# A change to a kernel

A Trainium2 kernel in raw Bass. Each change is traced through the code before it is run; then its result is given, and at the end why.

## The inputs

From the reference program:

~~~python
kernel_name = 'mk_vit_tower_d1_tok_img768_r4_afa6cb'
~~~

The reference program's inputs, by name, type and shape:

~~~text
x: float32 [8, 3, 128, 128]
L0_tok_ln_gamma: float32 [3840]
L0_tok_ln_beta: float32 [3840]
L0_tok_w: float32 [3840, 192]
L0_tok_b: float32 [192]
L0_attn_qkv_w: float32 [576, 192]
L0_attn_qkv_b: float32 [576]
L0_attn_out_w: float32 [192, 192]
L0_attn_out_b: float32 [192]
L0_ffn_router_w: float32 [8, 192]
L0_ffn_w1: float32 [8, 192, 768]
L0_ffn_b1: float32 [8, 768]
L0_ffn_w2: float32 [8, 768, 192]
L0_ffn_b2: float32 [8, 192]
~~~

## The kernel

This version passes the check below. Parts that the changes do not touch are left out, as marked.

~~~python
from contextlib import ExitStack
import concourse.bass as bass
from concourse import mybir
F32 = mybir.dt.float32
F32R = mybir.dt.float32r
U32 = mybir.dt.uint32
ALU = mybir.AluOpType
ACT = mybir.ActivationFunctionType
AX_X = mybir.AxisListType.X
P = 128
PATCH = 16
LN_EPS = 1e-5
# ... lines 13 to 15 left out
def vit_tower(nc, x, tok_gamma, tok_beta, tok_w, tok_b, qkv_w, qkv_b, out_w, out_b,
              router_w, w1, b1, w2, b2, out):
    B, C, IMG, _ = x.shape
    D = tok_w.shape[1]
    E, _, F = w1.shape
    GRID = IMG // PATCH
    S = GRID * GRID
    T = B * S
# ... lines 24 to 28 left out
    QR = PATCH // 2
    REM = D - P
    FC = F // P
    SPAN = 3 * D + D + E
# ... lines 33 to 39 left out
    PARTS = 2
    assert (D, HD, S, T, E, F) == (192, 16, 64, 512, 8, 768)
    with ExitStack() as ctx:
        def sb(name, shape, dt=F32):
            return ctx.enter_context(nc.sbuf_tensor(name, shape, dt))
        def sem(name):
            return ctx.enter_context(nc.semaphore(name))
        ps = ctx.enter_context(nc.psum_tensor("ps", [P, 8, 512], F32))
# ... lines 48 to 87 left out
        halo = sb("halo", [P, 4 * T])
        x_halo = halo[:, 0:2 * T].rearrange("p (k t) -> p k t", k=2)
        sq_halo = halo[:, 2 * T:].rearrange("p (k t) -> p k t", k=2)
# ... lines 91 to 99 left out
        outb_row = sb("outb_row", [P, D])
        st4 = sb("st4", [P, 6, TT])
        h_raw = sb("h", [P, TT * D])
        h = h_raw[:, :].rearrange("p (t d) -> p t d", t=TT)
        pick = h_raw[:, 0:2 * HALO].rearrange("p (k n) -> p k n", k=2)
        t_a = sb("t_a", [P, TT, D])
        beta_part = t_a[:, 0]
        raw = sb("raw", [P, 9 * 2 * P])
        wraw = raw[0:WROWS, :].rearrange("p (n d) -> p n d", n=9)
        wat = sb("wat", [P, 3, SPAN], F32R)
        b1raw = sb("b1raw", [E * FC, P])
        b1t = sb("b1t", [P, E * FC])
        bqk = sb("bqk", [P, 4])
        bias_v = sb("bias_v", [P, 2])
        const_row = sb("const_row", [P, D])
        bn = sb("bn", [P, 2, TT, 6])
        mv = sb("mv", [P, 2, TT, 2])
        ve = sb("ve", [P, 2, TT])
        rs = sb("rs", [P, 2, TT])
        norm = sb("norm", [P, TT * 2 * P])
        n1 = n2 = norm[:, :].rearrange("p (t n) -> p t n", t=TT)
        tiles = [a.rearrange("p (w q x) -> p w q x", w=GRID, q=QR)
                 for a in (stage0[:, 0:TT * 2 * P], stage0[:, TT * 2 * P:2 * TT * 2 * P], norm[:, :])]
        nt = sb("nt", [P, 4, T], F32R)
        G, TG = 2, 2 * P
# ... lines 125 to 130 stand in the diff
        qt = sq[:, 0, :, :]
        kbd_a = sq[:, 1, 1, :].rearrange("p (i g k) -> p i g k", i=G, g=8)
        near_t = sq[:, 1, 0, :].rearrange("p (g t) -> p g t", g=G)
        sq_part = sq[:, 2, 1, :]
        b2_rows = sq[:, 0:2].rearrange("p a b t -> p (a b t)")[:, 0:E * D]
        kbd_b = sq[:, 2, 0, 0:B * 4 * NK].rearrange("p (i g k) -> p i g k", i=G, g=4)
        NS = NK + 2
        sc = sb("sc", [P, TT, HEADS, NS])
        pr = sb("pr", [P, TT, HEADS, NS])
        mx = sb("mx", [P, TT, HEADS])
        den = sb("den", [P, TT, HEADS])
        rden = sb("rden", [P, TT, HEADS])
        ao = merge[:, 0:TT * 2 * P].rearrange("p (t n) -> p t n", t=TT)
        aot = big_r[:, 0:4 * T].rearrange("p (k t) -> p k t", k=4)
        h2 = merge[:, TT * 2 * P:TT * (2 * P + D)].rearrange("p (t n) -> p t n", t=TT)
        acc = h2
        n2t = big_r[:, 4 * T:8 * T].rearrange("p (k t) -> p k t", k=4)
        g_hi = big_r[:, 8 * T:12 * T].rearrange("p (k t) -> p k t", k=4)
        g_lo = big_r[:, 12 * T:16 * T].rearrange("p (k t) -> p k t", k=4)
        NG = 4
        gf = early[:, STAGE:STAGE + NG * T].rearrange("p (k t) -> p k t", k=NG)
        lg = sb("lg", [P, TT, E])
        top = sb("top", [P, TT, 8])
        topi = sb("topi", [P, TT, 8], U32)
        topf = sb("topf", [P, TT, 8])
        oh = sb("oh", [P, 2, TT, E])
        gs = sb("gs", [P, 4, TT])
        gates = sb("gates", [P, TT, E])
        lgt = halo[0:E, T:2 * T]
        d_gb, d_halo_w, d_tokb, d_rows, d_small, d_bqk, d_out = (
            sem(n) for n in ("d_gb", "d_halo_w", "d_tokb", "d_rows", "d_small", "d_bqk", "d_out"))
        d_img = [sem(f"d_img{c}") for c in range(C)]
        d_wsh = [[sem(f"d_wsh{half}_{s}") for s in range(SHIFTS)] for half in range(2)]
        d_stage = [sem("d_stage0"), sem("d_stage1")]
        s_first_cols = sem("s_first_cols")
        d_prev = [sem(f"d_prev{t}") for t in range(TT)]
        c_edge, c_pick, c_halo0, c_gath0, c_pool, c_band, c_shiftm, c_ones, c_mask, c_euler = (
            sem(n) for n in ("c_edge", "c_pick", "c_halo0", "c_gath0", "c_pool", "c_band", "c_shiftm", "c_ones",
                             "c_mask", "c_euler"))
        s_gbps, s_gb0, s_gb, s_picked, s_m, s_mw, s_gather = (
            sem(n) for n in ("s_gbps", "s_gb0", "s_gb", "s_picked", "s_m", "s_mw", "s_gather"))
        s_tile = [sem(f"s_tile{c}") for c in range(C)]
        s_xt, s_xhi, s_xlo, s_xsq = (sem(n) for n in ("s_xt", "s_xhi", "s_xlo", "s_xsq"))
# ... lines 174 to 180 stand in the diff
        s_t1, s_t2, s_h = (sem(n) for n in ("s_t1", "s_t2", "s_h"))
        s_bn, s_mv, s_ve, s_rs, s_n, s_ndup = (sem(n) for n in ("s_bn", "s_mv", "s_ve", "s_rs", "s_n", "s_ndup"))
        s_nt, s_nhi, s_nlo = (sem(n) for n in ("s_nt", "s_nhi", "s_nlo"))
        s_qt, s_qtsb, s_kt, s_kbd = (sem(n) for n in ("s_qt", "s_qtsb", "s_kt", "s_kbd"))
        s_vps, s_vbd, s_tok, s_vtok = (sem(n) for n in ("s_vps", "s_vbd", "s_tok", "s_vtok"))
        s_mask, s_maskx, s_prod, s_nearps, s_nearsb, s_sps, s_mx, s_sub, s_exp, s_rden = (
            sem(n) for n in ("s_mask", "s_maskx", "s_prod", "s_nearps", "s_nearsb", "s_sps", "s_mx", "s_sub", "s_exp", "s_rden"))
        s_ptps, s_pt, s_pv, s_nvp, s_nv, s_pvn, s_ao, s_aodup = (
            sem(n) for n in ("s_ptps", "s_pt", "s_pv", "s_nvp", "s_nv", "s_pvn", "s_ao", "s_aodup"))
        s_vbias, s_row, s_hrow, s_at, s_ahi, s_alo, s_op, s_h2 = (
            sem(n) for n in ("s_vbias", "s_row", "s_hrow", "s_at", "s_ahi", "s_alo", "s_op", "s_h2"))
        s_n2t, s_n2hi, s_n2lo = (sem(n) for n in ("s_n2t", "s_n2hi", "s_n2lo"))
        s_rl, s_rlsb, s_rt, s_gsub, s_gexp, s_gtop, s_gidx, s_gate = (
            sem(n) for n in ("s_rl", "s_rlsb", "s_rt", "s_gsub", "s_gexp", "s_gtop", "s_gidx", "s_gate"))
        d_b2, s_b2add = (sem(n) for n in ("d_b2", "s_b2add"))
        s_mm1, s_gelu, s_ghi, s_glo, s_mm2 = (sem(n) for n in ("s_mm1", "s_gelu", "s_ghi", "s_glo", "s_mm2"))
        s_w1hi, s_w2hi, s_w1m, s_w1lo, s_w2lo = (
            sem(n) for n in ("s_w1hi", "s_w2hi", "s_w1m", "s_w1lo", "s_w2lo"))
        s_evl, s_acc, s_dve = (sem(n) for n in ("s_evl", "s_acc", "s_dve"))
# ... lines 200 to 206 stand in the diff
        RB, VBB, RTB = 7, 3, 6
        EARLY = 3
        IDLE = 2
        LAG = 3
        HPB = [0, 1, 2, 3]
        AB = [4, 5, 6, 7]
        MERGES = [(0, c, s) for s in range(SHIFTS) for c in (0, 1)]
        MERGES += [(0, 2, s) for s in range(SHIFTS)]
        MERGES += [(1, c, s) for s in range(1, SHIFTS) for c in (0, 1)]
        MERGES += ["halo 0", (1, 2, 1), "halo 1", (1, 2, 2), (1, 2, 3), (1, 2, 4)]
        def merged(half, c, s=SHIFTS - 1):
            return MERGES.index((half, c, s)) + 1
        WGROUPS = [(0, 0, 4, 0), (1, 0, 4, 0), (0, 4, 4, 384), (1, 4, 4, 384)]
        XGROUPS = 2 * C
        OFF = [0, 1, -1, PATCH, -PATCH]
        def pieces(first, last):
            cut = first + (last - first) // 16 * 16
            return [(first, cut)] + [(cut, last)] * (cut < last)
        def loads_of(half, s):
            lo = half * P + OFF[s]
            return 16 * len(pieces(max(0, lo), min(2 * P, lo + P)))
        def gather_halo(k):
            px = img.rearrange("p c q (w x) -> p w c q x", x=PATCH)
            q_edge = QR - 1 if k == 0 else 0
            nc.gpsimd.tensor_copy(halo_g[:, k, 1:GRID, 0:3 * QR].rearrange("p w (c q) -> p w c q", c=C),
# ... lines 232 to 242 left out
        def split_low_w1(pool, e, slot):
            st, ws = staged[slot], wsplit[slot]
            pool.wait_ge(s_w1hi, e * 2 + 1)
            nc.gpsimd.tensor_tensor(ws[:, W1L:W1L + F], st[:, 0:F], ws[:, W1H:W1H + F].bitcast(F32),
                                    ALU.subtract).then_inc(s_w1m, 1)
            pool.wait_ge(s_w1m, e + 1)
            pool.wait_ge(s_w1hi, e * 2 + 2)
            nc.gpsimd.tensor_tensor(ws[REM:P, W1R:W1R + F], st[REM:P, F:2 * F],
                                    ws[REM:P, W1R:W1R + F].bitcast(F32), ALU.subtract).then_inc(s_w1lo, 1)
            pool.wait_ge(s_w1lo, e + 1)
        def split_low_w2(pool, e, slot):
# ... lines 254 to 257 left out
            nc.gpsimd.tensor_tensor(w2v[:, :, 0:D], st[:, 2 * F:].rearrange("p (c n) -> p c n", c=FC),
                                    w2v[:, :, D:].bitcast(F32), ALU.subtract).then_inc(s_w2lo, 1)
        def copy(o, a):
            return nc.scalar.activation(o, a, ACT.Copy)
        def split_high(slot, part):
            st, ws = staged[slot], wsplit[slot]
            if part < 2:
                to = (W1H, W1R)[part]
                copy(ws[:, to:to + F], st[:, part * F:(part + 1) * F]).then_inc(s_w1hi, 1)
            else:
                c = slice((part - 2) * FC // 2, (part - 1) * FC // 2)
                copy(ws[:, W2S:].rearrange("p (c n) -> p c n", c=FC)[:, c, D:],
                     st[:, 2 * F:].rearrange("p (c n) -> p c n", c=FC)[:, c]).then_inc(s_w2hi, 1)
        def small_dmas(sp):
# ... lines 272 to 278 left out
            for n, (o, m) in enumerate(((0, P), (P, REM), (D, P), (D + P, REM))):
                sp.dma_start(bqk[0:m, n:n + 1], qkv_b[o:o + m].unsqueeze(1),
                             allow_slow_non_contiguous=True).then_inc(d_bqk, 16)
            for rows, n, o in ((slice(0, P), 0, 2 * D), (slice(0, REM), 1, 2 * D + P), (slice(REM, P), 1, 2 * D + P)):
                sp.dma_start(bias_v[rows, n:n + 1], qkv_b[o:o + rows.stop - rows.start].unsqueeze(1),
# ... lines 284 to 302 left out
        def load_expert(sp, e, slot):
# ... lines 304 to 306 left out
            for half in range(2):
                sp.dma_start(st[half * REM:half * REM + REM, F:2 * F],
# ... lines 309 to 313 left out
        def _(sp):
            wv = tok_w.rearrange("(p k) e -> p (k e)", k=SHIFTS * C)
            for c in range(C):
                for part in range(PARTS):
                    rows = QR // PARTS
                    sp.dma_start(early[:, (c * PARTS + part) * rows * IMG:(c * PARTS + part + 1) * rows * IMG],
                                 x[:, c].rearrange("b (r p q) w -> p r b (q w)", p=PARTS, q=rows)[part])\
# ... lines 321 to 362 left out
        def _(pool):
# ... lines 364 to 432 left out
            then(nc.gpsimd.memset(tri[:], 0.0))
            then(nc.gpsimd.affine_select(out=tri[:], in_=tri[:], compare_op=ALU.is_ge, fill=NEG,
                                         base=0, pattern=[[-1, NK], [1, 8]], channel_multiplier=0))
            then(nc.gpsimd.tensor_tensor(tri_p[:], tri[:],
                                         group8[:, :].unsqueeze(1).broadcast_to([P, NK, 8]), ALU.mult))
            then(nc.gpsimd.memset(near[:], 0.0))
            then(nc.gpsimd.affine_select(out=near[:], in_=near[:], compare_op=ALU.not_equal, fill=NEG,
                                         base=0, pattern=[[-1, 2], [-8, 16]], channel_multiplier=1))
            then(nc.gpsimd.affine_select(out=near[:, 1], in_=near[:, 1], compare_op=ALU.not_equal, fill=NEG,
                                         base=0, pattern=[[-S, 16]], channel_multiplier=1))
            for e in range(E):
                nc.gpsimd.memset(iota_e[:, e:e + 1], float(e)).then_inc(c_mask, 1)
            pool.wait_ge(s_wlo, 2 * C + 1)
            pool.wait_ge(s_beta, 1)
            nc.gpsimd.memset(vv[0:1, :, 1], 0.0).then_inc(s_first_cols, 1)
            nc.gpsimd.memset(qk_prod[:, :, 1, :, 0:1], 0.0).then_inc(s_first_cols, 1)
            def rstd(which, g):
                pool.wait_ge(s_ve, which * G + g + 1)
                nc.gpsimd.tensor_tensor(rs[:, which, 2 * g:2 * g + 2], ve[:, which, 2 * g:2 * g + 2],
                                        neg_half[:, 0:2], ALU.pow).then_inc(s_rs, 1)
            pool.wait_ge(c_ones, 3)
            for g in range(G):
                ts = slice(2 * g, 2 * g + 2)
                pool.wait_ge(s_stat, g + 1)
# ... lines 457 to 462 stand in the diff
            split_low_w2(pool, 0, 0)
            pool.wait_ge(s_n, TT)
            pool.wait_ge(s_row, 1)
            nc.gpsimd.tensor_tensor(h[:, :, :], h[:, :, :], const_row[:, :].unsqueeze(1).broadcast_to([P, TT, D]),
                                    ALU.add).then_inc(s_hrow, 1)
            def near_values(g):
                ts = slice(2 * g, 2 * g + 2)
                pool.wait_ge(s_exp, g + 1)
                for s in range(2):
                    nc.gpsimd.tensor_tensor(part_sum[g][:, s].rearrange("p t (g d) -> p t g d", d=HD),
                                            vv[:, ts, s].rearrange("p t (g d) -> p t g d", d=HD),
                                            pr[:, ts, :, NK + s].unsqueeze(3).broadcast_to([P, 2, HEADS, HD]),
                                            ALU.mult).then_inc(s_nvp, 1)
                pool.wait_ge(s_nvp, 2 * g + 2)
                nc.gpsimd.tensor_tensor(part_sum[g][:, 0], part_sum[g][:, 0], part_sum[g][:, 1],
                                        ALU.add).then_inc(s_nv, 1)
            for g in range(G):
                pool.wait_ge(s_vtok, 2 * g + 2)
                for t in (2 * g, 2 * g + 1):
                    pool.wait_ge(d_prev[t], 16 * len(pieces(1, P)))
                near_values(g)
            pool.wait_ge(s_nv, G)
            rstd(1, 0)
            rstd(1, 1)
# ... lines 487 to 497 left out
        def _(act):
# ... lines 499 to 504 left out
            copy(gb[:, :, 0].rearrange("p h (k c) -> p h k c", c=C), gb_nat[:, :, :, 0:C]).then_inc(s_gb0, 1)
            for g in range(XGROUPS):
                c, wh = g // 2, g % 2
                act.wait_ge(s_xt, g + 1)
                src = ps[:, XB[g], :].rearrange("p (w y k b) -> p k b y w", w=4, k=2, b=B)
                for out_t, s_done in ((xh, s_xhi), (sq, s_xsq)):
                    if out_t is xh:
                        dst = xh[:, c:2 * C:C, :]
                    else:
                        dst = sq[:, c]
                    dst = dst.rearrange("p k (b y w) -> p k b y w", b=B, w=GRID)[:, :, :, :, 4 * wh:4 * wh + 4]
                    nc.scalar.activation(dst, src, ACT.Copy if out_t is xh else ACT.Square).then_inc(s_done, 1)
            for k in range(2):
                for wh in range(2):
                    act.wait_ge(s_ht, 2 * k + wh + 1)
                    src = ps[:, HB[2 * k + wh], :].rearrange("p (w y h b) -> p h b y w", w=4, b=B, h=2)
                    dst = x_halo[:, k].rearrange("p (b y w) -> p b y w", b=B, y=GRID)[:, :, :, 4 * wh:4 * wh + 4]
                    copy(dst[0:64], src[0:64, k]).then_inc(s_hcopy, 1)
                    to, of = ((1, 0), (0, 1))[k]
                    rows = GRID - 1
                    copy(dst[64:HALO, :, to:to + rows], src[64:HALO, 1 - k, :, of:of + rows]).then_inc(s_hcopy, 1)
            def merged_high(half, c):
                act.wait_ge(s_merge, merged(half, c))
                copy(wlmh[:, half * C + c, HIGH0:], w_sum[:, half, c]).then_inc(s_whi, 1)
            def small_high(n):
                rem, _, _, col = WGROUPS[n]
# ... lines 531 to 536 stand in the diff
            merged_high(0, 0)
            merged_high(0, 1)
            act.wait_ge(d_wsh[1][0], loads_of(1, 0))
            for c in range(C):
                nc.scalar.activation(w_sum[:, 1, c], wsh[:, 0, 1, c * D:(c + 1) * D], ACT.Copy,
                                     scale=gb[:, 1, 0, c:c + 1]).then_inc(s_scaled, 1)
            act.wait_ge(s_hcopy, 8)
            act.wait_ge(s_hedge, 2)
            nc.scalar.activation(sq_halo[0:HALO], x_halo[0:HALO], ACT.Square).then_inc(s_hsq, 1)
            merged_high(0, 2)
            copy(xh[0:HALO, 2 * C:NX], x_halo[0:HALO]).then_inc(s_hhi, 1)
            act.wait_ge(c_ones, 3)
            copy(wlmh[0:HALO, 2 * C:NX, D:D + 2],
                 ones_f[0:HALO, 0:4].rearrange("p (k n) -> p k n", k=2)).then_inc(s_mw, 1)
            merged_high(1, 0)
            merged_high(1, 1)
            act.wait_ge(d_small, 16 * SMALL_DMAS)
            copy(wraw[:, 0:8, D:], wraw[:, 0:8, P:D]).then_inc(s_wdup, 1)
            copy(wraw[0:E, 8, D:], wraw[0:E, 8, P:D]).then_inc(s_wdup, 1)
            act.wait_ge(s_sumsq, 1)
            copy(sq_part, ps[:, SQB, :]).then_inc(s_sqpart, 1)
            act.wait_ge(s_merge, MERGES.index("halo 1") + 1)
            copy(wlmh[0:HALO, 2 * C:NX, HIGH0:], wm_halo[0:HALO]).then_inc(s_whi, 1)
# ... lines 560 to 566 stand in the diff
            copy(u_bias[:], ps[:, BETAB, 0:2 * D].rearrange("p (k n) -> p k n", k=2)).then_inc(s_bias, 1)
            nc.scalar.activation(st4[:, 1], ps[:, BETAB, 400:400 + 2 * TT:2], ACT.Copy,
# ... lines 569 to 574 stand in the diff
            small_high(3)
            copy(b1t[:], ps[:, WB[3], 400:400 + E * FC]).then_inc(s_wathi, 1)
            def high_parts(g, ps_ready, banks, dst, done):
                act.wait_ge(ps_ready, g + 1)
                copy(dst[:, 0:4:2, g * TG:(g + 1) * TG],
                     ps[:, banks[g], :].rearrange("p (k t) -> p k t", k=2)).then_inc(done, 1)
            def transposed_q(g):
                cols = slice(g * TG, (g + 1) * TG)
                act.wait_ge(s_qt, g + 1)
                nc.scalar.activation(qt[:, 0, cols], ps[:, QB[g], 0:TG], ACT.Identity,
                                     bias=bqk[:, 0:1]).then_inc(s_qtsb, 1)
                nc.scalar.activation(qt[0:REM, 1, cols], ps[0:REM, QB[g], TG:2 * TG], ACT.Identity,
                                     bias=bqk[0:REM, 1:2]).then_inc(s_qtsb, 1)
            def values(g):
                act.wait_ge(s_tok, 2 * g + 2)
                copy(vv[:, 2 * g:2 * g + 2, 0], ps[:, VB[g], 0:2 * D].rearrange("p (t n) -> p t n", t=2)).then_inc(s_vtok, 2)
            def near_rows(g):
                act.wait_ge(s_nearps, g + 1)
                copy(near_t[:, g], ps[:, NB[g], 0:TG]).then_inc(s_nearsb, 1)
            def exponentials(g):
                act.wait_ge(s_sub, g + 1)
                nc.scalar.activation(pr[:, 2 * g:2 * g + 2], sc[:, 2 * g:2 * g + 2], ACT.Exp,
                                     scale=float(HD) ** -0.5).then_inc(s_exp, 1)
            def transposed_p(g):
                act.wait_ge(s_ptps, g + 1)
                copy(ptsb[:, g * TG:(g + 1) * TG], ps[0:PROWS, PTB[g], 0:TG]).then_inc(s_pt, 1)
            def last_columns_again(which, g, dst):
                for t in (2 * g, 2 * g + 1):
                    act.wait_ge(s_n, which * TT + t + 1)
                    copy(dst[:, t, D:], dst[:, t, P:D]).then_inc(s_ndup, 1)
# ... lines 605 to 627 left out
            for g in range(G):
                act.wait_ge(s_ao, g + 1)
                copy(ao[:, 2 * g:2 * g + 2, D:], ao[:, 2 * g:2 * g + 2, P:D]).then_inc(s_aodup, 1)
# ... lines 631 to 635 left out
            def pair(i, last, first=False):
                for j in range(2 * FC):
# ... lines 638 to 642 left out
                    copy(g_hi[:, j % NG], gf[:, j % NG]).then_inc(s_ghi, 1)
# ... lines 644 to 654 left out
        def _(pe):
# ... lines 656 to 665 left out
            def warm(count):
                for _ in range(count):
# ... lines 668 to 701 left out
            def rows(ch):
                return slice(0, P if ch < 2 * C else HALO)
            ORDER = (0, 1, 2, 3, 4, 6, 7, 5)
            def embed(ch, t):
                tok = slice(t * P, (t + 1) * P)
                nc.tensor.matmul(ps[:, EMB0 + t, 0:LMH], xh[rows(ch), ch, tok], wlmh[rows(ch), ch, :],
                                 start=(ch == ORDER[0]), stop=False)
                return nc.tensor.matmul(ps[:, EMB0 + t, D:LMH], xl[rows(ch), ch, tok], wlmh[rows(ch), ch, D:],
# ... lines 710 to 717 left out
            def small_transposes(n):
                rem, r0, nr, _ = WGROUPS[n]
                for r in range(nr):
                    mm = nc.tensor.transpose(ps[:, WB[n], r * WROWS:(r + 1) * WROWS],
                                             wraw[:, r0 + r, rem * P:(rem + 1) * P], ident[0:WROWS, 0:WROWS])
                if r0:
                    mm = nc.tensor.transpose(ps[:, WB[n], 384:384 + E], wraw[0:E, 8, rem * P:(rem + 1) * P],
                                             ident[0:E, 0:E])
                if n == 3:
                    mm = nc.tensor.transpose(ps[:, WB[n], 400:400 + E * FC], b1raw[:], ident[0:E * FC, 0:E * FC])
                mm.then_inc(s_watps, 1)
# ... lines 729 to 744 left out
            pe.wait_ge(s_mw, 1)
            pe.wait_ge(s_xhi, 4)
            pe.wait_ge(s_xlo, 4)
            chunk(0)
            chunk(1)
            beta_products(1, (2, 3, 4))
            pe.wait_ge(s_xhi, XGROUPS)
            pe.wait_ge(s_xlo, XGROUPS)
            chunk(2)
            pe.wait_ge(s_m, 1)
            pe.wait_ge(s_xsq, XGROUPS)
            pe.wait_ge(s_hsq, 1)
            for n in range(NX):
                tile = slice(n % 4 * 32, n % 4 * 32 + 32)
                if n < 2 * C:
                    c, half = n % C, n // C
                    mm = nc.tensor.matmul(ps[tile, SQB, :], mcol[:, half, 0:1].broadcast_to([P, 32]), sq[:, c, half],
                                          start=(n < 4), stop=(n >= 4))
                else:
                    mm = nc.tensor.matmul(ps[tile, SQB, :], ones_f[0:HALO, 0:32], sq_halo[0:HALO, n - 2 * C],
                                          start=False, stop=True)
            mm.then_inc(s_sumsq, 1)
            chunk(3)
            chunk(4)
            pe.wait_ge(s_wdup, 2)
# ... lines 770 to 776 stand in the diff
                beta_product(gb_halo[0:HALO, k], w_halo[0:HALO, k])
            pe.wait_ge(d_tokb, 16)
            beta_product(band[0:1, BAND0 - 1:BAND0 + 1], tokb_row[:]).then_inc(s_beta, 1)
            pe.wait_ge(s_hhi, 1)
            pe.wait_ge(s_hlo, 1)
            pe.wait_ge(s_mw, 2)
            chunk(2 * C, (0, 1))
            chunk(2 * C + 1, (0, 1))
            pe.wait_ge(s_first, 1)
            pe.wait_ge(s_betapart, 1)
            for k in range(2):
                nc.tensor.matmul(ps[:, BETAB, k * D:(k + 1) * D], first_rows[:, k:k + 1].broadcast_to([P, P]), beta_part,
                                 start=True, stop=True)
            for t in range(TT):
                mm = nc.tensor.matmul(ps[:, BETAB, 400 + 2 * t:402 + 2 * t], sq_part[:, t * P:(t + 1) * P],
# ... lines 792 to 797 stand in the diff
            pe.wait_ge(s_watlo, 1)
            small_transposes(3)
            def transposes(g, src, ready, count, banks, done, again=None):
                for r in range(2):
                    for n in range(2):
                        t = 2 * g + n
                        if r == 0:
                            pe.wait_ge(ready, count(t))
                        elif again:
                            pe.wait_ge(again, count(t))
                        mm = nc.tensor.transpose(ps[:, banks[g], r * TG + n * P:r * TG + (n + 1) * P],
                                                 src[:, t, r * P:(r + 1) * P], ident)
                mm.then_inc(done, 1)
            def nx(cols):
                return lambda a: nt[:, a, cols]
            def wx_(cols):
                return lambda b: wat[:, b, cols]
            def transposed_q(g):
                cols = slice(g * TG, (g + 1) * TG)
                triple(ps[:, QB[g], 0:TG], nx(cols), wx_(slice(0, P)), False)
                triple(ps[0:REM, QB[g], TG:2 * TG], nx(cols), wx_(slice(P, D)), False).then_inc(s_qt, 1)
            def transposed_k(g):
                cols = slice(g * TG, (g + 1) * TG)
                triple(ps[:, KB[g], 0:TG], nx(cols), wx_(slice(D, D + P)), False)
                triple(ps[0:REM, KB[g], TG:2 * TG], nx(cols), wx_(slice(D + P, 2 * D)), False).then_inc(s_kt, 1)
# ... lines 823 to 832 left out
            def masks(g):
                pe.wait_ge(s_maskx, 1)
                nc.tensor.matmul(ps[:, SB[g], 0:2 * HEADS * NS], ident, mask_x[:, :].rearrange("p t g s -> p (t g s)"),
                                 start=True, stop=False)
            def scores_of(g):
                return ps[:, SB[g], 0:2 * HEADS * NS].rearrange("p (t g s) -> p t g s", t=2, s=NS)
            def strided_scores(g):
                pe.wait_ge(s_qtsb, 2 * g + 2)
                pe.wait_ge(s_kbd, 2 * g + 2)
                for n, (m, kbd, heads) in enumerate(((P, kbd_a, slice(0, 8)), (REM, kbd_b, slice(8, HEADS)))):
                    for b in range(4 * g, 4 * g + 4):
                        rows = slice(b % 2 * S, (b % 2 + 1) * S)
                        nc.tensor.matmul(scores_of(g)[rows, b // 2 % 2, heads, 0:NK], qt[0:m, n, b * S:(b + 1) * S],
                                         kbd[0:m, g, :, b % 4 * NK:(b % 4 + 1) * NK], start=False, stop=False)
            def near_by_heads(g):
                pe.wait_ge(s_qtsb, 2 * g + 2)
                pe.wait_ge(s_prod, 4 * g + 4)
                for n, m in enumerate((P, REM)):
# ... lines 851 to 862 left out
            def keep_busy(count, bank=N2B[1]):
                for _ in range(count):
                    nc.tensor.matmul(ps[:, bank, :], wat[:, 0, 0:P], wat[:, 0, 0:512], start=True, stop=True)
            def transposed_p(g):
                pe.wait_ge(s_exp, g + 1)
                for n in range(2):
                    mm = nc.tensor.transpose(ps[0:PROWS, PTB[g], n * P:(n + 1) * P],
                                             pr[:, 2 * g + n].rearrange("p g s -> p (g s)"), ident)
                mm.then_inc(s_ptps, 1)
            def strided_values(g):
                pe.wait_ge(s_vbd, 2 * g + 2)
                pe.wait_ge(s_pt, g + 1)
                for b in range(4 * g, 4 * g + 4):
                    n = b // 2 % 2
                    mm = nc.tensor.matmul(ps[b % 2 * S:(b % 2 + 1) * S, PVB[g], n * D:(n + 1) * D],
                                          ptsb[:, b * S:(b + 1) * S], vbd[0:PROWS, b], start=True, stop=True)
                mm.then_inc(s_pv, 1)
            def projection(g):
                own = [slice((2 * g + n) * P, (2 * g + n + 1) * P) for n in range(2)]
                w = wx_(slice(OUT0, OUT0 + D))
                pe.wait_ge(s_ahi, g + 1)
                high_products(ps[:, OB[g], 0:D], lambda a: aot[:, a, own[0]], w, True)
                pe.wait_ge(s_alo, g + 1)
                low_products(ps[:, OB[g], 0:D], lambda a: aot[:, a, own[0]], w, True)
                triple(ps[:, OB[g], D:2 * D], lambda a: aot[:, a, own[1]], w, True).then_inc(s_op, 1)
# ... lines 888 to 895 stand in the diff
            transposes(0, n1, s_n, lambda t: t + 1, NTB, s_nt, s_ndup)
            pe.wait_ge(s_t2, 2)
            first_half = slice(0, TG)
            pe.wait_ge(s_nhi, 1)
            high_products(ps[:, QB[0], 0:TG], nx(first_half), wx_(slice(0, P)))
            high_products(ps[:, KB[0], 0:TG], nx(first_half), wx_(slice(D, D + P)))
            pe.wait_ge(s_nlo, 1)
            low_products(ps[:, QB[0], 0:TG], nx(first_half), wx_(slice(0, P)))
            triple(ps[0:REM, QB[0], TG:2 * TG], nx(first_half), wx_(slice(P, D)), False).then_inc(s_qt, 1)
# ... lines 905 to 911 stand in the diff
                mm = nc.tensor.matmul(ps[:, VBB, 0:D], bias_v[:, col:col + 1].broadcast_to([P, P]),
                                      wat[:, part, OUT0:OUT0 + D].bitcast(F32), start=(n == 0), stop=(n == 2))
            mm.then_inc(s_vbias, 1)
# ... lines 915 to 920 stand in the diff
            pe.wait_ge(s_nlo, 2)
            transposed_q(1)
            near_scores(0)
            pe.wait_ge(s_row, 1)
            transposed_k(1)
            values(2)
            values(3)
            strided_scores(1)
            near_by_heads(1)
            repeated_v(0)
            repeated_v(1)
            transposed_p(0)
            near_scores(1)
            strided_values(0)
            repeated_v(2)
            repeated_v(3)
            transposed_p(1)
            transposes(0, ao, s_ao, lambda t: t // 2 + 1, ATB, s_at, s_aodup)
            strided_values(1)
            projection(0)
            pe.wait_ge(s_vbd, TT)
            transposes(1, ao, s_ao, lambda t: t // 2 + 1, ATB, s_at, s_aodup)
            keep_busy(3)
            projection(1)
            offs = (W1H, W1L, W1R)
# ... lines 946 to 1030 left out
        def _(dve):
            def tt(o, a, b, op):
                return nc.vector.tensor_tensor(o, a, b, op)
# ... lines 1034 to 1045 left out
            def low_pixels(g):
# ... lines 1047 to 1054 left out
                tt(part(xl), src, part(xh).bitcast(F32), ALU.subtract).then_inc(s_xlo, 1)
# ... lines 1056 to 1090 left out
            def low_weights(n, ch, source, rows):
                dve.wait_ge(s_whi, n)
                tt(wlmh[rows, ch, 0:D], source, wlmh[rows, ch, HIGH0:].bitcast(F32), ALU.subtract).then_inc(s_wlo, 1)
# ... lines 1094 to 1107 left out
            tt(picked[0:HALO], ps[0:HALO, UB, 0:60].rearrange("p (k j n) -> p k j n", k=2, j=2),
               column[0:HALO].unsqueeze(2).broadcast_to([HALO, 2, 2, SHIFTS * C]), ALU.mult).then_inc(s_picked, 1)
            merge(0, 2, 3)
            dve.wait_ge(s_picked, 1)
            nc.vector.tensor_reduce(gb_halo[0:HALO], picked[0:HALO], AX_X, ALU.add).then_inc(s_gb, 1)
            merge(0, 2, 4)
            merge(1, 0, 1)
            merge(1, 1, 1)
            low_weights(3, 2, w_sum[:, 0, 2], slice(0, P))
            for s in range(2, SHIFTS):
                merge(1, 0, s)
                merge(1, 1, s)
            dve.wait_ge(s_gb, 2)
            dve.wait_ge(d_halo_w, 16 * HALO_W_DMAS)
            merge_halo(0)
            merge(1, 2, 1)
            low_weights(4, C, w_sum[:, 1, 0], slice(0, P))
            merge_halo(1)
            low_weights(5, C + 1, w_sum[:, 1, 1], slice(0, P))
            merge(1, 2, 2)
            dve.wait_ge(s_hhi, 1)
            tt(xl[0:HALO, 2 * C:NX], x_halo[0:HALO], xh[0:HALO, 2 * C:NX].bitcast(F32),
               ALU.subtract).then_inc(s_hlo, 1)
            merge(1, 2, 3)
            merge(1, 2, 4)
            low_weights(6, slice(2 * C, NX), wm_halo[0:HALO], slice(0, HALO))
            low_weights(7, C + 2, w_sum[:, 1, 2], slice(0, P))
# ... lines 1135 to 1149 stand in the diff
                link(nc.vector.tensor_scalar(st4[:, 0, ts].unsqueeze(2), ps[:, EMB0 + 2 * g:EMB0 + 2 * g + 2, D:D + 1],
                                             -1.0 / FEAT, None, ALU.mult))
                dve.wait_ge(s_meansq, 1)
                link(tt(st4[:, 2, ts], st4[:, 0, ts], st4[:, 0, ts], ALU.mult))
                link(tt(st4[:, 3, ts], st4[:, 1, ts], st4[:, 2, ts], ALU.subtract))
                nc.vector.tensor_scalar(st4[:, 4, ts], st4[:, 3, ts], LN_EPS, None, ALU.add).then_inc(s_stat, 1)
            def less_mean(g):
                for t in (2 * g, 2 * g + 1):
                    nc.vector.scalar_tensor_tensor(out=t_a[:, t], in0=u_sum, scalar=st4[:, 0, t:t + 1],
                                                   in1=ps[:, EMB0 + t, HIGH0:LMH], op0=ALU.mult,
                                                   op1=ALU.add).then_inc(s_t1, 1)
            def with_low_weights(g):
                for t in (2 * g, 2 * g + 1):
                    dve.wait_ge(s_t1, t + 1)
                    tt(t_a[:, t], t_a[:, t], ps[:, EMB0 + t, 0:D], ALU.add).then_inc(s_t2, 1)
            def embedding(g):
                dve.wait_ge(s_pow, g + 1)
                for t in (2 * g, 2 * g + 1):
                    dve.wait_ge(s_t2, t + 1)
                    nc.vector.scalar_tensor_tensor(out=h[:, t], in0=t_a[:, t], scalar=st4[:, 5, t:t + 1],
                                                   in1=bias_row, op0=ALU.mult, op1=ALU.add).then_inc(s_h, 1)
            def statistics(which, g, src, ready, count):
                for t in (2 * g, 2 * g + 1):
                    dve.wait_ge(ready, count(t))
                    nc.vector.bn_stats(bn[:, which, t], src[:, t]).then_inc(s_bn, 1)
# ... lines 1175 to 1180 left out
            def normalised(which, g, src, dst):
                dve.wait_ge(s_rs, which * G + g + 1)
                for t in (2 * g, 2 * g + 1):
                    nc.vector.tensor_scalar(dst[:, t, 0:D], src[:, t], mv[:, which, t, 0:1],
                                            rs[:, which, t:t + 1], ALU.subtract, ALU.mult).then_inc(s_n, 1)
            def low_parts(g, hi_ready, banks, dst, done):
                dve.wait_ge(hi_ready, g + 1)
                cols = slice(g * TG, (g + 1) * TG)
                tt(dst[:, 1:4:2, cols], ps[:, banks[g], :].rearrange("p (k t) -> p k t", k=2),
                   dst[:, 0:4:2, cols].bitcast(F32), ALU.subtract).then_inc(done, 1)
            def key_blocks(g):
                dve.wait_ge(d_bqk, 16 * BQK_DMAS)
                dve.wait_ge(s_kt, g + 1)
                for kbd, m, n, gs_ in ((kbd_a, P, 0, 8), (kbd_b, REM, 1, 4)):
                    keys = ps[0:m, KB[g], n * TG:(n + 1) * TG:STRIDE]
                    nc.vector.scalar_tensor_tensor(
                        out=kbd[0:m, g], in0=keys.unsqueeze(1).broadcast_to([m, gs_, 4 * NK]),
                        scalar=bqk[0:m, 2 + n:3 + n],
                        in1=head_of_row[0:m, 0:gs_].unsqueeze(2).broadcast_to([m, gs_, 4 * NK]),
                        op0=ALU.add, op1=ALU.mult).then_inc(s_kbd, 1)
            patch_statistics(0)
            dve.wait_ge(s_bias, 1)
            less_mean(0)
            with_low_weights(0)
            embedding(0)
# ... lines 1206 to 1212 stand in the diff
            embedding(1)
            statistics(0, 1, h, s_h, lambda t: t + 1)
            normalised(0, 1, h, n1)
            key_blocks(0)
            def near_products(g):
                dve.wait_ge(s_first_cols, 2)
                dve.wait_ge(s_qtsb, 2 * g + 2)
                for n, m in enumerate((P, REM)):
                    for s in range(2):
                        nc.vector.scalar_tensor_tensor(
                            out=qk_prod[0:m, g, s, n, s:TG], in0=ps[0:m, KB[g], n * TG:(n + 1) * TG - s],
                            scalar=bqk[0:m, 2 + n:3 + n], in1=qt[0:m, n, g * TG + s:(g + 1) * TG],
                            op0=ALU.add, op1=ALU.mult).then_inc(s_prod, 1)
            def v_blocks(n):
                dve.wait_ge(s_vps, n + 1)
                tt(vbd[0:PROWS, 2 * n:2 * n + 2].rearrange("p b (g d) -> p b g d", d=HD),
                   ps[0:PROWS, VRB[n], 0:2 * D].rearrange("p (b g d) -> p b g d", b=2, d=HD),
                   head_of_key[0:PROWS, :].unsqueeze(1).unsqueeze(3).broadcast_to([PROWS, 2, HEADS, HD]),
                   ALU.mult).then_inc(s_vbd, 1)
            def scores(g):
                ts = slice(2 * g, 2 * g + 2)
                dve.wait_ge(s_sps, g + 1)
                from_pe = ps[:, SB[g], 0:2 * HEADS * NS].rearrange("p (t g s) -> p t g s", t=2, s=NS)
                nc.vector.tensor_reduce(mx[:, ts], from_pe, AX_X, ALU.max).then_inc(s_mx, 1)
                dve.wait_ge(s_mx, g + 1)
                tt(sc[:, ts], from_pe, mx[:, ts].unsqueeze(3).broadcast_to([P, 2, HEADS, NS]),
                   ALU.subtract).then_inc(s_sub, 1)
# ... lines 1240 to 1244 left out
            def outputs(g):
# ... lines 1246 to 1249 left out
                tt(acc_g[:, 1], acc_g[:, 0], ps[:, PVB[g], 0:2 * D].rearrange("p (t n) -> p t n", t=2),
# ... lines 1251 to 1253 left out
                tt(ao[:, ts, 0:D].rearrange("p t (g d) -> p t g d", d=HD),
# ... lines 1255 to 1260 left out
            tt(const_row[:], ps[:, VBB, 0:D], outb_row[:], ALU.add).then_inc(s_row, 1)
# ... lines 1262 to 1274 left out
            def residual(g):
# ... lines 1276 to 1278 left out
                tt(h2[:, ts], h[:, ts], ps[:, OB[g], 0:2 * D].rearrange("p (t n) -> p t n", t=2),
# ... lines 1280 to 1288 left out
            def two_largest():
# ... lines 1290 to 1296 left out
                tt(gs[:, 0], top[:, :, 1], top[:, :, 0], ALU.subtract).then_inc(s_gsub, 1)
            def their_experts():
# ... lines 1299 to 1303 left out
                for n in range(2):
                    link(tt(oh[:, n], iota3, topf[:, :, n:n + 1].broadcast_to([P, TT, E]), ALU.is_equal))
            def gate_values():
# ... lines 1307 to 1309 left out
                link(tt(gs[:, 3], gs[:, 1], gs[:, 2], ALU.mult))
                for n in range(2):
                    link(tt(oh[:, n], oh[:, n], gs[:, 2 + n].unsqueeze(2).broadcast_to([P, TT, E]), ALU.mult))
                tt(gates[:], oh[:, 0], oh[:, 1], ALU.add).then_inc(s_gate, 1)
# ... lines 1314 to 1321 left out
            def low_hidden(i, j):
                dve.wait_ge(s_ghi, i * (2 * FC) + j + 1)
                tt(g_lo[:, j % NG], gf[:, j % NG], g_hi[:, j % NG].bitcast(F32), ALU.subtract).then_inc(s_glo, 1)
# ... lines 1325 to 1390 left out
~~~

## The check

Each version is built for the chip and then run in the instruction-level simulator with its race detector on. The run must end, and the outputs must be finite and agree with the reference within bounds. A version can fail by a data race, a semaphore race, a deadlock, NaN or inf, wrong values, a read of memory that it has not written, or a refusal by the build. The simulator fills memory that was never written with NaN and refuses most reads of bytes that still belong to an earlier tile.

## Change 1, to the kernel above

~~~diff
--- before.py
+++ after.py
@@ -125,6 +125,7 @@
         vv = shifted[:, 0:TT * 2 * D].rearrange("p (t s n) -> p t s n", t=TT, s=2)
         qk_prod = shifted[:, TT * 2 * D:TT * 2 * D + G * 4 * TG].rearrange("p (g s k t) -> p g s k t", g=G, s=2, k=2)
         vbd = shifted[:, TT * 5 * D:TT * 5 * D + B * D].rearrange("p (b n) -> p b n", b=B)
+        wat_raw = halo[:, 0:2 * (SPAN - 384)].rearrange("p (k n) -> p k n", k=2)
         part_sum = [a.rearrange("p (r t n) -> p r t n", r=2, t=2) for a in (halo[:, 4 * D:8 * D], raw[:, 8 * D:12 * D])]
         PROWS = HEADS * (NK + 2)
         ptsb = halo[0:PROWS, 3 * T:4 * T]
@@ -174,7 +175,8 @@
         s_ht, s_hcopy, s_hedge, s_hhi, s_hlo, s_hsq = (
             sem(n) for n in ("s_ht", "s_hcopy", "s_hedge", "s_hhi", "s_hlo", "s_hsq"))
         s_merge, s_scaled, s_whi, s_wlo = (sem(n) for n in ("s_merge", "s_scaled", "s_whi", "s_wlo"))
-        s_wdup, s_watps, s_wathi, s_watlo = (sem(n) for n in ("s_wdup", "s_watps", "s_wathi", "s_watlo"))
+        s_wdup, s_watps, s_wathi, s_watlo, s_watlo_v, s_watraw = (
+            sem(n) for n in ("s_wdup", "s_watps", "s_wathi", "s_watlo", "s_watlo_v", "s_watraw"))
         s_beta, s_bias, s_emb, s_sumsq, s_meansq = (sem(n) for n in ("s_beta", "s_bias", "s_emb", "s_sumsq", "s_meansq"))
         s_first, s_betapart, s_sqpart = (sem(n) for n in ("s_first", "s_betapart", "s_sqpart"))
         s_stat, s_pow = (sem(n) for n in ("s_stat", "s_pow"))
@@ -200,7 +202,7 @@
         block = ctx.enter_context(nc.Block())
         XB = [1, 2, 3, 4, 5, 6]
         HB = [1, 2, 3, 4]
-        WB = [5, 0, 6, 5]
+        WB = [5, 0, 0, 5]
         EMB0, SQB, UB, BETAB = 1, 6, 0, 7
         NTB, QB, KB, VB, VRB, NB, SB = (6, 5), (2, 4), (1, 3), (6, 5), (1, 6, 3, 5), (2, 4), (0, 7)
         PTB, PVB, ATB, OB, N2B = (2, 4), (0, 7), (1, 6), (2, 4), (3, 5)
@@ -457,6 +459,16 @@
                 nc.gpsimd.tensor_tensor(st4[:, 5, ts], st4[:, 4, ts], neg_half[:, ts], ALU.pow).then_inc(s_pow, 1)
                 if g == 0:
                     rstd(0, 0)
+            for n in (2, 3):
+                pool.wait_ge(s_watraw, n - 1)
+                if n == 3:
+                    pool.wait_ge(s_watlo_v, 1)
+                rem = WGROUPS[n][0]
+                rows = slice(REM, P) if rem else slice(0, P)
+                nc.gpsimd.tensor_tensor(wat[rows, 2 if rem else 1, 384:], wat_raw[rows, n - 2],
+                                        wat[rows, 2 if rem else 0, 384:].bitcast(F32),
+                                        ALU.subtract).then_inc(s_watlo_v, 1)
+            pool.wait_ge(s_watlo_v, 2)
             rstd(0, 1)
             pool.wait_ge(s_nlo, G)
             split_low_w1(pool, 0, 0)
@@ -531,6 +543,10 @@
                 act.wait_ge(s_watps, n + 1)
                 width = 384 if col == 0 else SPAN - 384
                 copy(wat[:, 2 if rem else 0, col:col + width], ps[:, WB[n], 0:width]).then_inc(s_wathi, 1)
+                if col:
+                    act.wait_ge(s_hlo, 1)
+                    act.wait_ge(s_wathi, n + 1)
+                    copy(wat_raw[:, n - 2], ps[:, WB[n], 0:width]).then_inc(s_watraw, 1)
             act.wait_ge(s_m, 1)
             copy(wlmh[:, 0:2 * C, D:D + 2].rearrange("p (h c) k -> p h c k", h=2),
                  mcol[:, :, :].unsqueeze(2).broadcast_to([P, 2, C, 2])).then_inc(s_mw, 1)
@@ -560,7 +576,6 @@
             merged_high(1, 2)
             small_high(0)
             small_high(1)
-            small_high(2)
             act.wait_ge(s_beta, 1)
             copy(beta_part, ps[:, BETAB, 0:D]).then_inc(s_betapart, 1)
             act.wait_ge(s_beta, 2)
@@ -569,6 +584,7 @@
                                  scale=1.0 / FEAT).then_inc(s_meansq, 1)
             act.wait_ge(s_mask, 2)
             copy(mask_x[:], mask[:, :].unsqueeze(1).unsqueeze(1).broadcast_to([P, 2, HEADS, NS])).then_inc(s_maskx, 1)
+            small_high(2)
             act.wait_ge(d_stage[0], 16 * STAGE_DMAS)
             split_high(0, 0)
             split_high(0, 1)
@@ -770,7 +786,6 @@
             small_transposes(0)
             small_transposes(1)
             pe.wait_ge(s_sqpart, 1)
-            small_transposes(2)
             pe.wait_ge(s_gb, 2)
             pe.wait_ge(d_halo_w, 16 * HALO_W_DMAS)
             for k in range(2):
@@ -792,6 +807,8 @@
                                       first_rows[:, 0:1].broadcast_to([P, 2]), start=True, stop=True)
             mm.then_inc(s_beta, 1)
             chunk(2 * C - 1, (0, 1))
+            pe.wait_ge(s_watlo, 2)
+            small_transposes(2)
             chunk(2 * C, (2, 3))
             chunk(2 * C + 1, (2, 3))
             chunk(2 * C - 1, (2, 3))
@@ -888,8 +905,6 @@
             pe.wait_ge(s_meansq, 1)
             pe.wait_ge(s_watlo, 2)
             pe.wait_ge(s_bias, 1)
-            pe.wait_ge(s_watlo, 3)
-            masks(0)
             masks(1)
             for _ in range(IDLE):
                 nc.tensor.matmul(ps[:, NTB[0], :], xh[:, 0, 0:P], xh[:, 0, :], start=True, stop=True)
@@ -905,7 +920,7 @@
             low_products(ps[:, KB[0], 0:TG], nx(first_half), wx_(slice(D, D + P)))
             triple(ps[0:REM, KB[0], TG:2 * TG], nx(first_half), wx_(slice(D + P, 2 * D)), False).then_inc(s_kt, 1)
             pe.wait_ge(s_t2, TT)
-            pe.wait_ge(s_watlo, 4)
+            pe.wait_ge(s_watlo_v, 2)
             pe.wait_ge(s_wathi, 5)
             pe.wait_ge(d_bqk, 16 * BQK_DMAS)
             for n, (col, part) in enumerate(((0, 0), (0, 1), (1, 2))):
@@ -915,6 +930,8 @@
             values(0)
             transposes(1, n1, s_n, lambda t: t + 1, NTB, s_nt, s_ndup)
             values(1)
+            pe.wait_ge(s_watraw, 1)
+            masks(0)
             strided_scores(0)
             near_by_heads(0)
             pe.wait_ge(s_nhi, 2)
@@ -1135,15 +1152,14 @@
             dve.wait_ge(c_mask, E)
             nc.vector.tensor_reduce(mask[:, 0:NK], tri_p[:], AX_X, ALU.add).then_inc(s_mask, 1)
             nc.vector.tensor_reduce(mask[:, NK:], near[:], AX_X, ALU.min).then_inc(s_mask, 1)
-            def small_low_parts(groups):
-                for n in groups:
-                    rem, _, _, col = WGROUPS[n]
-                    width = 384 if col == 0 else SPAN - 384
-                    dve.wait_ge(s_wathi, n + 1 + (n == 3))
-                    rows = slice(REM, P) if rem else slice(0, P)
-                    tt(wat[rows, 2 if rem else 1, col:col + width], ps[rows, WB[n], 0:width],
-                       wat[rows, 2 if rem else 0, col:col + width].bitcast(F32), ALU.subtract).then_inc(s_watlo, 1)
-            small_low_parts((0, 1, 2))
+            def small_low_part(n):
+                rem, width = WGROUPS[n][0], 384
+                dve.wait_ge(s_wathi, n + 1)
+                rows = slice(REM, P) if rem else slice(0, P)
+                tt(wat[rows, 2 if rem else 1, 0:width], ps[rows, WB[n], 0:width],
+                   wat[rows, 2 if rem else 0, 0:width].bitcast(F32), ALU.subtract).then_inc(s_watlo, 1)
+            small_low_part(0)
+            small_low_part(1)
             def patch_statistics(g):
                 ts = slice(2 * g, 2 * g + 2)
                 dve.wait_ge(s_emb, g + 1)
@@ -1206,7 +1222,6 @@
             statistics(0, 0, h, s_h, lambda t: t + 1)
             patch_statistics(1)
             normalised(0, 0, h, n1)
-            small_low_parts((3,))
             less_mean(1)
             low_parts(0, s_nhi, NTB, nt, s_nlo)
             with_low_weights(1)
~~~

### Trace

1. Hunks in order.
- A view `wat_raw = halo[:, 0:2 * (SPAN - 384)]` appears.
- Semaphores `s_watlo_v` and `s_watraw` appear.
- `WB[2]` goes from bank 6 to bank 0.
- Pool gains two subtractions into `wat[..., 384:]`.
- ACT's `small_high` gains a second PSUM copy into `wat_raw`.
- ACT's `small_high(2)` moves behind the `mask_x` copy.
- PE's `small_transposes(2)` moves behind `chunk(2 * C - 1, (0, 1))`, with a wait on `s_watlo` 2.
- PE's early `masks(0)` and the wait on `s_watlo` 3 go; the wait on 4 becomes `s_watlo_v` 2.
- `masks(0)` returns after `values(1)` with a wait on `s_watraw` 1.
- DVE keeps only groups 0 and 1; group 3's block goes.

2. Sizes. SPAN = 3·192 + 192 + 8 = 776, so each group is 392 columns and `wat_raw` takes halo columns 0 to 783. It is a view, so SBUF does not grow. The sources `ps[:, WB[n], 0:392]` are covered by four transposes ending at 384, plus `384:384 + E` = 384:392. `b1raw` goes to 400:448. Two more semaphores leave the printed total near 150.

3. Who else holds halo columns 0 to 783? `x_halo` is 0:1024. Its printed readers are ACT's Square, ACT's copy to `xh` (`s_hhi`) and DVE's `tt(xl[0:HALO, ...], x_halo...)`, which increments `s_hlo`. ACT writes `wat_raw` only after `act.wait_ge(s_hlo, 1)`, and DVE issued that read after `s_hhi` 1. For the Square, PE passes `pe.wait_ge(s_hsq, 1)` before the transposes that raise `s_watps` to 3, and ACT waits for that 3. The write is behind every printed reader. `sq_halo` starts at 1024, outside the view.

4. Later tenants. `part_sum[0]` is halo 768:1536, which overlaps `wat_raw` in columns 768 to 783, the tail of group 3. Can `near_values(0)` overwrite these before the subtraction reads them? Both are Pool work, and program order alone does not cover Pool. The line `pool.wait_ge(s_watlo_v, 2)` stands between them, and the second subtraction itself followed `s_watraw` 2, so ACT's write is also complete. `lgt` (512:1024 on 8 partitions) belongs to the router, and PE has by then passed `s_watlo_v` 2. `ptsb` starts at 1536.

5. Bank 0. Before group 2 the tenant is group 1. Its ACT read raises `s_wathi` to 2, and its DVE read follows that and raises `s_watlo` to 2; PE waits for 2 before `small_transposes(2)`. `UB` is also 0, but its use precedes group 1. After group 2, ACT reads twice: the copy to `wat` (`s_wathi` 3), then `act.wait_ge(s_wathi, n + 1)` with n = 2, then the copy raising `s_watraw` to 1. `masks(0)` waits for that 1, so neither ACT read can meet PE's `start=True` write. No printed PE instruction touches bank 0 between; `SB[0]` and `PVB[0]` come later. No collision arises here.

6. Is the mask still first in its accumulation? `masks(0)` precedes `strided_scores(0)` and `near_by_heads(0)`, and the strided products use `start=False`. The Trainium skill says a `first_mm` write clears the bank's written bits and overwrites, so old transposes in bank 0 leave nothing under the mask. `masks` still waits on `s_maskx`.

7. Banks 5 and 6. `small_transposes(3)` overwrites group 0 in bank 5 after `s_watlo` 1, which follows both group 0 reads. ACT then reads bank 5 three times: `wat`, `wat_raw`, `b1t`. PE's next printed bank 5 use is `transposes(1, n1, ...)`, behind `s_watlo_v` 2 (hence `s_watraw` 2) and `s_wathi` 5. Bank 6 no longer holds a weight group; before the idle matmuls into `NTB[0]` its reader was the `sq_part` copy, covered by `s_sqpart`.

8. Counts. `s_wathi`: groups 0, 1, 2, 3 give 1 to 4 and `b1t` gives 5, still in that order after the move, since `small_high(2)` stays ahead of `small_high(3)`. PE's transposes also keep order 0 to 3. `s_watraw` reaches 2 and Pool asks for n − 1 = 1 and 2. `s_watlo_v` reaches 2; Pool asks for 1 before its second subtraction. Each semaphore has one incrementing engine, with waits between its increments or in-order queues. `s_watlo` ends at 2; no printed wait asks for more. Left-out PE lines cannot be checked for one.

9. Operands and values. Pool reads only SBUF: `wat_raw` and `wat` bitcast to F32, writing F32R as `split_low_w1` does. The rule that GpSimd cannot reach PSUM is kept through ACT's copy. Group 2 writes `wat[0:128, 1, 384:]` from part 0. Group 3 writes rows 64:128 of part 2 in place, leaving rows 0:64 high, which matches the removed DVE arithmetic. An fp32 Copy leaves the transposed value whole.

10. Users of `wat[..., 384:]`. The Q and K products use columns 0:384, finished by `s_watlo` 2. The bias product (`OUT0`) and `values(0)` follow `s_watlo_v` 2, which covers all low parts.

11. Can the longer chain lock? Pool enters the new block after `s_stat` 2 and after `rstd(0, 0)`. `s_stat` 2 comes from DVE `patch_statistics(1)`, which needs `s_emb` and `statistics(0, 0)`, needing `s_pow` 1, given at g = 0. `s_watraw` 1 needs `s_watps` 3: PE passes `s_watlo` 2, which DVE gives before its patch statistics, from ACT's groups 0 and 1. `s_beta` 2 precedes `small_transposes(2)` on PE, so ACT's earlier wait is free. `s_watraw` 2 needs `s_watps` 4, which PE issues before it waits on any `s_n`. ACT then reaches `last_columns_again` and `high_parts(0)`.

12. PE's wait on `s_watlo_v` 2 therefore needs only work already released. `rstd(0, 1)` behind the block delays `normalised(0, 1)`, and PE's `transposes(1)` waits for that after `s_watlo_v`; nothing in the block waits for `transposes(1)`. DVE's `low_parts(0)` needs `s_nhi` 1, from PE `transposes(0)`, which needs nothing later from Pool than `s_rs` 1. No cycle closes.

13. DVE lost its wait on `s_wathi` 5. Its following `low_parts(0)` waits on `s_nhi` 1, which ACT issues after `b1t`, so later DVE work keeps that order.

14. Weighing: no fault emerges from the printed lines. The riskiest access is ACT's write of `wat_raw` over `x_halo`, closed by `act.wait_ge(s_hlo, 1)`; next is the 16-column overlap with `part_sum[0]`, closed by `pool.wait_ge(s_watlo_v, 2)`. What remains is an unseen halo user or an unseen wait on `s_watlo`. The forecast is that the version passes.

Verdict before the run: it passes the check (chance of passing: 85 in 100).

### Result

The version passed the check. It also gave the right result on a Trainium2 chip.

## Why change 1 passed

A near version failed with a data race:

~~~text
RaceCondition: Serialization hazard (Pool instruction with Q7 core 4 reading SBUF partitions 64-79 then Pool instruction with Q7 core 0 reading SBUF partitions 64-79): the earlier instruction is Pool instruction #76 and engine Pool is only synchronized with Pool instructions through #73 when the current instruction issues; two Q7 cores both reading, or both writing, the same 16 SBUF partitions at the same time can corrupt data and hang the Pool engine (seen on trn2 hardware). Make the Pool engine wait for the earlier instruction's completion before it issues the current one.
Earlier instruction:
[cut]
~~~

From that version to this one:

~~~diff
--- before.py
+++ after.py
@@ -462,4 +462,6 @@
             for n in (2, 3):
                 pool.wait_ge(s_watraw, n - 1)
+                if n == 3:
+                    pool.wait_ge(s_watlo_v, 1)
                 rem = WGROUPS[n][0]
                 rows = slice(REM, P) if rem else slice(0, P)
@@ -467,4 +469,5 @@
                                         wat[rows, 2 if rem else 0, 384:].bitcast(F32),
                                         ALU.subtract).then_inc(s_watlo_v, 1)
+            pool.wait_ge(s_watlo_v, 2)
             rstd(0, 1)
             pool.wait_ge(s_nlo, G)
~~~

The easiest place to break is Pool's two added subtractions. Group 2 uses `slice(0, P)`, so its operands start at partition 0 and Q7 core 4 reads partitions 64-79. Group 3 uses `slice(REM, P)` with REM = 64, so core 0 reads those same partitions. Pool's program order does not order one core against another, as the Trainium skill's GPSIMD page says. That two cores must not both read, or both write, the same 16 partitions at once comes from the message, and that rule decides the case.

Here `if n == 3:` with `pool.wait_ge(s_watlo_v, 1)` makes group 3 issue only after group 2 completes. `pool.wait_ge(s_watlo_v, 2)` then holds `rstd(0, 1)`, whose operands start at 0 again, until group 3 is done.

The near version lacks both waits. Its message has core 4 first, then core 0, both reading 64-79: an operand starting at 0 followed by one starting at 64. That fits group 2 followed by group 3, so #76 is likely the group 2 subtraction. The reverse pair, group 3 then `rstd(0, 1)`, is what the second wait prevents; no run shows it by itself.

The trace in hindsight. The forecast was right. Steps 4 and 8 came closest to the cause: step 4 says "program order alone does not cover Pool" and uses the wait for 2, but only for the 16 columns 768 to 783 shared with `part_sum[0]`; step 8 lists the wait for 1 only as a count. Neither notes that group 3 starts at partition 64, which moves partitions 64-79 from core 4 to core 0, so the main risk closed without its reason. Steps 11 and 13 place `high_parts` after the `b1t` copy; its call is in left-out lines, but its definition stands after that copy, so the order holds. Step 8 leaves open an unseen `s_watlo` wait. The pass settles in the simulator the doubts about an unseen halo user and that wait.

To carry over. When consecutive Pool compute instructions get operands with different start partitions, recount which Q7 core serves each 16 partitions and look for a completion wait between every such pair, in both directions, even where no bytes are shared.
